# A change to a kernel

A Trainium2 kernel in raw Bass. Each change is traced through the code before it is run; then its result is given, and at the end why.

## The inputs

From the reference program:

~~~python
kernel_name = 'mk_seq_preln_d1_jaxref_r8_246a9d'
~~~

The reference program's inputs, by name, type and shape:

~~~text
L0_attn_x: float32 [4, 256, 256]
L0_attn_w_attn: float32 [256, 768]
L0_attn_b_attn: float32 [768]
L0_attn_w_proj: float32 [256, 256]
L0_attn_b_proj: float32 [256]
L0_ffn_router_w: float32 [64, 256]
L0_ffn_w1: float32 [64, 96, 256]
L0_ffn_v1: float32 [64, 96, 256]
L0_ffn_w2: float32 [64, 96, 256]
~~~

## The kernel

This version passes the check below. Parts that the changes do not touch are left out, as marked.

~~~python
from contextlib import ExitStack
import concourse.bass as bass
from concourse import mybir
F32 = mybir.dt.float32
BF16 = mybir.dt.bfloat16
F16 = mybir.dt.float16
U32 = mybir.dt.uint32
ALU = mybir.AluOpType
ACT = mybir.ActivationFunctionType
AX = mybir.AxisListType
P = 128
B, T, C = 4, 256, 256
H, D = 16, 16
E, TOPK, F, CAP = 64, 8, 96, 32
KC = C // P
HT = T // P
NT = B * HT
HG = 8
NU = B * H // HG
PARTS = [(0, 0), (0, 1), (1, 0), (1, 1), (0, 2), (2, 0)]
KP = D * len(PARTS)
EPS = 1e-5
SCALE = D ** -0.5
MASKED = -1e30
EG = P // CAP
NG = E // EG
ROW = C + E
NTOK = B * T
TS = P // B
FINISH = [2, 3, 0, 1]
W2S = 9
PIECES = 6
STP = 3
WARM_UP = 11
BATCH = {"project": lambda s: (s - 4) // 2 if s % 2 == 0 and s >= 4 else None,
         "router": lambda s: (s - 5) // 2 if s % 2 and s >= 5 else None,
         "weights": lambda s: (s - 6) // 2 if s % 2 == 0 and s >= 6 else None}
N_PACK = 1 + len(PARTS) + sum(pq > pk for pq, pk in PARTS)
ATTN_CONSTS = 2
MOE_CONSTS = 5 + NG // 2
ALWAYS = 3
MORE = 4
AHEAD = 4
def misc_schedule():
    order = []
    for s in range(NU):
        if s:
            order.append(("negmax", s - 1))
        if BATCH["router"](s) is not None:
            order += [("xt", BATCH["router"](s)), ("logits", BATCH["router"](s))]
        if BATCH["project"](s) is not None:
            order.append(("proj", BATCH["project"](s)))
    order += [("negmax", NU - 1), ("proj", B - 2), ("xt", B - 2), ("logits", B - 2), ("proj", B - 1), ("xt", B - 1),
              ("logits", B - 1)]
    return {use: n for n, use in enumerate(order)}
def build(nc, x, wqk, bqk, wv, bv, wproj, bproj, rwt, w13, w2, out):
    with ExitStack() as ctx:
        ent = ctx.enter_context
        def sb(name, shape, dt):
            return ent(nc.sbuf_tensor(name, shape, dt))
        def sem(name):
            return ent(nc.semaphore(name))
        x_sb = sb("x_sb", [P, NT, C], F32)
        id32 = sb("id32", [P, P], F32)
        id16 = sb("id16", [P, P], BF16)
        causal = sb("causal", [P, P], BF16)
        before = sb("before", [P, 7, P], BF16)
        ones = sb("ones", [P, 4 * P], BF16)
        zero16 = sb("zero16", [P, P], BF16)
        need = sb("need", [E, 1], F32)
        need_at = sb("need_at", [E, HT * B], F32)
        digit = sb("digit", [1, 2, NG // 2], F32)
        past = sb("past", [1, 2, 2, NG // 2], F32)
        reach_f = sb("reach_f", [1, 2], F32)
        reach_i = sb("reach_i", [1, 2], U32)
        spread = sb("spread", [E, NG, P], BF16)
        tokid = sb("tokid", [P, NTOK], F16)
        w_proj = sb("w_proj", [P, KC, C], F32)
        w_rt = sb("w_rt", [P, KC, E], F32)
        b_v = sb("b_v", [P, C], F32)
        b_proj = sb("b_proj", [P, C], F32)
        b_qk = sb("b_qk", [P, 4], F32)
        stats = sb("stats", [P, B, HT, 6], F32)
        mv = sb("mv", [P, B, HT, 2], F32)
        ve = sb("ve", [P, B, HT], F32)
        rstd = sb("rstd", [P, B, HT], F32)
        mhalf = sb("mhalf", [P, HT], F32)
        sel = sb("sel", [P, NT, E], BF16)
        slot_c = sb("slot_c", [P, 2], F32)
        pc = sb("pc", [P, EG], F32)
        eq4 = sb("eq4", [P, EG], F32)
        cnt = sb("cnt", [P, HT, NG], F32)
        tok_n = sb("tok_n", [P, NG], F32)
# ... lines 94 to 115 left out
        def place(name, shape, dt, offset=None):
            n = size[dt]
            for d in shape[1:]:
                n *= d
            n = (n + 31) // 32 * 32
            if offset is None:
                offset = at[0]
                at[0] += n
                assert at[0] <= top, (name, at[0], top)
            return nc.alloc_sbuf_tensor_at(name, shape, dt, offset=offset)
        rows_at = at[0]
        rows = place("rows", [P, NT, ROW], F32)
        x_tok = nc.alloc_sbuf_tensor_at("x_tok", [P, NT, C], F32, offset=rows_at)
        W13B, W2B = EG * KC * 2 * F * 4, EG * C * 4
        w13_at, w2_at = {}, {}
# ... lines 131 to 137 left out
        vz_at = at[0]
        vz = place("vz", [P, NT, H, 32], F32)
        for n in range(4):
            w2_at[5 + n] = vz_at + n * W2B
# ... lines 142 to 149 left out
        res = place("res", [P, 2, 4, T], F32)
        a_end = at[0] = max(at[0], a_at + 5 * W13B + W2B)
        free_chunks = min(3, (top - a_end) // W13B)
        for n in range(5):
# ... lines 154 to 176 left out
        xrow = nc.dram_tensor("xrow", [NTOK, ROW], F32, kind="Internal").ap()
        ps = [ent(nc.psum_tensor(f"pair{n}", [P, 1024], F32)) for n in range(4)]
        def bank(n):
            return ps[n // 2][:, (n % 2) * 512:(n % 2) * 512 + 512]
# ... lines 181 to 183 left out
        ones_ready, slotc_ready = sem("ones_ready"), sem("slotc_ready")
        v_ones, id_ready, attn_const, moe_const = sem("v_ones"), sem("id_ready"), sem("attn_const"), sem("moe_const")
        var_ready, rstd_ready, xn_ready = sem("var_ready"), sem("rstd_ready"), sem("xn_ready")
        xt_ps, xt_ready = sem("xt_ps"), sem("xt_ready")
# ... lines 188 to 202 left out
        rows_out = [sem(f"rows_out{b}") for b in range(B)]
        need_ready, need_ps, need_in, x_tok_in, zero_ready = (sem("need_ready"), sem("need_ps"), sem("need_in"),
                                                              sem("x_tok_in"), sem("zero_ready"))
        cum_ps, cumc_dve, cumc_act = sem("cum_ps"), sem("cumc_dve"), sem("cumc_act")
        spread_ps, count_dve, count_act, tok_ready = (sem("spread_ps"), sem("count_dve"), sem("count_act"),
# ... lines 208 to 215 left out
        tokn_ready = sem("tokn_ready")
        hot_ready, comb_ps, fin_ready, out_done = sem("hot_ready"), sem("comb_ps"), sem("fin_ready"), sem("out_done")
        dve_step = sem("dve_step")
        pool_step = sem("pool_step")
        MISC = misc_schedule()
        misc = bank(7)
        up_bank, down_bank = bank(4), bank(5)
        def pv_bank(u):
            return bank(6 if u < NU - 1 else 0)
        def rank_bank(g, half):
            return bank((2 if g < AHEAD and g % 2 else 6) + half)
        N_SMALL = 4 * 16
        q_of = lambda b, g, h, lo, hi, k: pack[b][0:k, h, 0, g, lo:hi]
# ... lines 229 to 231 left out
        def _(sp):
            def load_w13(g):
                sp.dma_start(w13_sb[g][:, :, :, :], w13[g]).then_inc(w13_in[g], 16)
            def load_w2(g):
                sp.dma_start(w2_sb[g % W2S][:, :, :], w2[g]).then_inc(w2_in[g], 16)
            def load_x(b):
                sp.dma_start(x_sb[:, b::B, :], x[b].rearrange("(h p) c -> p h c", p=P)).then_inc(x_in[b], 16)
            load_x(0)
            sp.dma_start(w_qk[:, :, :], wqk.rearrange("(k p) n -> p k n", p=P)).then_inc(wqk_in, 16)
# ... lines 241 to 253 left out
            for b in range(B):
                pair = spl[:, b % 2, :, :]
                for n, (pq, pk) in enumerate(PARTS):
                    if n == 0:
                        sp.wait_ge(h_ready, 4 * (b + 1))
                    if n == 1:
                        sp.wait_ge(m_ready, b + 1)
                    if n == 4:
                        sp.wait_ge(l_ready, b + 1)
                    dst = pack[b][n * D:(n + 1) * D, :, :, :, :]
                    iq, ik = 2 * pq, 2 * pk + 1
                    if ik > iq:
                        sp.dma_start(dst.rearrange("d h a g t -> d h (a g t)"),
                                     pair[:, iq:ik + 1:ik - iq, :]).then_inc(packed[b], 16)
                    else:
                        sp.dma_start(dst[:, :, 0, :, :].rearrange("d h g t -> d h (g t)"),
                                     pair[:, iq, :]).then_inc(packed[b], 16)
                        sp.dma_start(dst[:, :, 1, :, :].rearrange("d h g t -> d h (g t)"),
                                     pair[:, ik, :]).then_inc(packed[b], 16)
                if b < 3:
                    load_w13(b)
            late = list(range(3, 8))
            for s in range(1, 2 * B + 6):
                if s <= NU:
                    u = s - 1
                    sp.wait_ge(misc_free, MISC["negmax", u] + 1)
                    sp.dma_start(pack[u // 2][KP:KP + 2, :, 0, u % 2, :], nmt[:, u % 2, :])\
                      .then_inc(negrow_in[u % 2], 16)
                if s == 1:
                    for b in range(B):
                        sp.wait_ge(packed[b], 16 * N_PACK)
                    sp.wait_ge(l_ready, B)
                    sp.wait_ge(v_ready, HT * B)
                if late:
                    load_w13(late.pop(0))
                    if not late:
                        load_w2(0)
                for b in range(B):
                    if s == 2 * b + 4:
                        sp.wait_ge(st_ps, STP * (2 * b + 2))
                        load_w13(8 + 2 * b)
                        load_w13(9 + 2 * b)
                        load_w2(1 + b)
                    if s == 2 * b + 7:
                        sp.wait_ge(rows_ready, HT * (b + 1))
                        sp.dma_start(xrow.rearrange("(h s b) c -> b s h c", b=B, h=HT)[b],
                                     rows[:, b::B, :]).then_inc(rows_out[b], 16)
                if s == 2 * B + 4:
                    sp.wait_ge(pv_ps, NU)
                    for n in range(5, W2S):
                        load_w2(n)
            for b in range(B):
                sp.wait_ge(rows_out[b], 16)
            for b in range(B):
                for j in range(NT // HT):
                    sp.dma_start(x_tok[TS * b:TS * (b + 1), j::NT // HT, :],
                                 x_sb[TS * j:TS * (j + 1), b::B, :]).then_inc(x_tok_in, 16)
            for g in range(W2S, NG):
                sp.wait_ge(down_ps, g - W2S + 1)
                load_w2(g)
            for n, pair in enumerate(FINISH):
                sp.wait_ge(fin_ready, n + 1)
                for k in (2 * pair, 2 * pair + 1):
                    sp.dma_start(out[:, k * TS:(k + 1) * TS, :], x_tok[:, k, :]).then_inc(out_done, 16)
            sp.wait_ge(out_done, 16 * NT)
        @block.gpsimd
        def _(pool):
            steps = [0]
            def link(ins):
                steps[0] += 1
                ins.then_inc(pool_step, 1)
                pool.wait_ge(pool_step, steps[0])
            link(pool.memset(id32[:, :], 0.0))
            pool.affine_select(out=id32[:, :], in_=id32[:, :], compare_op=ALU.not_equal, fill=1.0, base=0,
                               pattern=[[-1, P]], channel_multiplier=1).then_inc(id_ready, 1)
            link(pool.memset(mhalf[:, :], -0.5))
            def pow_rstd(b, ready, done):
                pool.wait_ge(ready, b + 1)
                pool.tensor_tensor(out=rstd[:, b, :], in0=ve[:, b, :], in1=mhalf[:, :],
                                   op=ALU.pow).then_inc(done, 1)
            for b in range(B - 1):
                pow_rstd(b, var_ready, rstd_ready)
                if b == 0:
                    pool.memset(vz[:, 0::B, :, D:], 1.0).then_inc(v_ones, 1)
            for b in range(B):
                pool.wait_ge(m_ready, b + 1)
                if b >= 2:
                    pool.wait_ge(packed[b - 2], 16 * N_PACK)
                pool.tensor_tensor(out=spl[:, b % 2, 4:6, :].rearrange("p a n -> p (a n)"),
                                   in0=res[:, b % 2, :, :].rearrange("p m t -> p (m t)"),
                                   in1=spl[:, b % 2, 2:4, :].rearrange("p a n -> p (a n)"),
                                   op=ALU.subtract).then_inc(l_ready, 1)
                if b == 0:
                    pow_rstd(B - 1, var_ready, rstd_ready)
                    for n in range(1, B):
                        pool.memset(vz[:, n::B, :, D:], 1.0).then_inc(v_ones, 1)
                pool.wait_ge(xn_ready, HT * (b + 1))
                if b == 0:
                    pool.wait_ge(small_in, N_SMALL)
                for t in range(HT):
                    pool.tensor_tensor(out=x_sb[:, t * B + b, :], in0=x_sb[:, t * B + b, :], in1=b_proj[:, :],
                                       op=ALU.add).then_inc(xb_ready, 1)
                if b == 1:
                    link(pool.memset(id16[:, :], 0.0))
                    pool.affine_select(out=id16[:, :], in_=id16[:, :], compare_op=ALU.not_equal, fill=1.0, base=0,
                                       pattern=[[-1, P]], channel_multiplier=1).then_inc(attn_const, 1)
                    link(pool.memset(causal[:, :], 0.0))
                    pool.affine_select(out=causal[:, :], in_=causal[:, :], compare_op=ALU.is_ge, fill=MASKED, base=0,
                                       pattern=[[-1, P]], channel_multiplier=1).then_inc(attn_const, 1)
            def causal_zero(n):
                pool.wait_ge(exp_done, n + 1)
                buf, j = n % (2 * STP), n % STP
                v = pt[:, buf, :].rearrange("p (h t) -> p h t", t=T if j < 2 else P)[:, :, 0:P]
                pool.affine_select(out=v, in_=v, compare_op=ALU.is_ge, fill=0.0, base=0,
                                   pattern=[[0, 4 if j < 2 else 8], [1, P]], channel_multiplier=-1)\
                    .then_inc(causal_done, 1)
            def moe_consts(part):
                if part == 0:
                    link(pool.memset(before[:, :, :], 1.0))
                    pool.affine_select(out=before[:, 0:3, :], in_=before[:, 0:3, :], compare_op=ALU.is_gt, fill=0.0,
                                       base=0, pattern=[[0, 3], [1, P]], channel_multiplier=-1).then_inc(moe_const, 1)
                    pool.affine_select(out=before[:, 3:7, :], in_=before[:, 3:7, :], compare_op=ALU.is_ge, fill=0.0,
                                       base=0, pattern=[[0, 4], [1, P]], channel_multiplier=-1).then_inc(moe_const, 1)
                elif part == 1:
                    link(pool.memset(spread[:, :, :], 0.0))
                elif part == 2:
                    pool.affine_select(out=spread[:, :, :].rearrange("e g (q c) -> e g q c", q=EG),
                                       in_=spread[:, :, :].rearrange("e g (q c) -> e g q c", q=EG),
                                       compare_op=ALU.not_equal, fill=1.0, base=0,
                                       pattern=[[-EG, NG], [-1, EG], [0, CAP]], channel_multiplier=1)\
                        .then_inc(moe_const, 1)
                elif part == 3:
                    pool.iota(tokid[:, :].rearrange("p (k b s) -> p k b s", k=NT, b=B),
                              pattern=[[P, NT], [1, B], [B, TS]], base=0, channel_multiplier=0,
                              allow_small_or_imprecise_dtypes=True).then_inc(moe_const, 1)
                elif part == 4:
                    pool.memset(zero16[:, :], 0.0).then_inc(zero_ready, 1)
                    for n in range(NG // 2):
                        pool.memset(digit[:, :, n], 4.0 ** n).then_inc(moe_const, 1)
                    link(pool.memset(eq4[:, :], 1.0))
                    link(pool.affine_select(out=eq4[:, :], in_=eq4[:, :], compare_op=ALU.is_ge, fill=0.0, base=0,
                                            pattern=[[-CAP, EG]], channel_multiplier=1))
                    link(pool.affine_select(out=eq4[:, :], in_=eq4[:, :], compare_op=ALU.is_ge, fill=0.0,
                                            base=CAP - 1, pattern=[[CAP, EG]], channel_multiplier=-1))
                    link(pool.iota(pc[:, :], pattern=[[-CAP, EG]], base=0, channel_multiplier=1,
                                   allow_small_or_imprecise_dtypes=True))
                    pool.tensor_tensor(out=pc[:, :], in0=pc[:, :], in1=eq4[:, :], op=ALU.mult)\
                        .then_inc(moe_const, 1)
            for s in range(1, NU):
                if s == 2:
                    causal_zero(0)
                if s >= 2:
                    causal_zero(STP * (s - 2) + 1)
                    causal_zero(STP * (s - 2) + 2)
                if s > 1:
                    causal_zero(STP * (s - 1))
                if BATCH["project"](s) is not None:
                    pow_rstd(BATCH["project"](s), var2_ready, rstd2_ready)
                if s >= 3:
                    moe_consts(s - 3)
            for n in range(STP * (NU - 2) + 1, STP * NU - 1):
                causal_zero(n)
            pow_rstd(B - 2, var2_ready, rstd2_ready)
            causal_zero(STP * NU - 1)
            pow_rstd(B - 1, var2_ready, rstd2_ready)
            def gather(g):
                if g % 2 == 0:
                    pool.wait_ge(tok_ready, g // 2 + 1)
                if g == 0:
                    for b in range(B):
                        pool.wait_ge(rows_out[b], 16)
                if g >= 4:
                    pool.wait_ge(xg_ps, g - 3)
                    pool.wait_ge(gate_ready, g - 3)
                pool.indirect_dma_start(out=grow[:, g % 4, :], out_offset=None, in_=xrow,
                                        in_offset=bass.IndirectOffsetOnAxis(ap=tok_i[:, g:g + 1], axis=0))\
                    .then_inc(row_in[g % 4], 16)
            for g in range(NG):
                gather(g)
        @block.scalar
        def _(act):
            def copy_xt(b):
                act.wait_ge(xt_ps, b + 1)
                if b >= 2:
                    act.wait_ge(v_ps, b - 1)
                act.activation(xnt[:, b % 2, :, :].rearrange("p k t -> p (k t)"), bank(b % 2),
                               ACT.Copy).then_inc(xt_ready, 1)
            copy_xt(0)
# ... lines 442 to 455 left out
            def exp_piece(n):
                act.wait_ge(st_ps, n + 1)
                if n >= 2 * STP:
                    act.wait_ge(pv_ps, n // STP - 1)
                act.activation(pt[:, n % (2 * STP), :], ps[1 + n % 2][:, :], ACT.Exp).then_inc(exp_done, 1)
            def copy_negmax(u):
                act.wait_ge(misc_ps, MISC["negmax", u] + 1)
                if u >= 2:
                    act.wait_ge(negrow_in[u % 2], 16 * (u // 2))
                act.activation(nmt[:, u % 2, :], misc[0:2 * HG, 0:P].bitcast(BF16), ACT.Copy).then_inc(misc_free, 1)
            def copy_yv(u):
                act.wait_ge(pv_ps, u + 1)
                if u:
                    act.wait_ge(yv_ps, u)
                act.activation(yv[:, :, :].rearrange("p a t -> p (a t)"), pv_bank(u), ACT.Copy).then_inc(yv_ready, 1)
            def copy_yt(u):
                act.wait_ge(yt_ps, u + 1)
                if u >= 4:
                    act.wait_ge(misc_ps, MISC["proj", u // 2 - 2] + 1)
                act.activation(y_t[:, u // 2 % 2, u % 2, :], pv_bank(u)[:, 0:T], ACT.Copy).then_inc(yt_ready, 1)
            def copy_xn2(b):
                act.wait_ge(misc_ps, MISC["xt", b] + 1)
                act.activation(xt2[:, :, :].rearrange("p k t -> p (k t)"), misc[:, :], ACT.Copy).then_inc(misc_free, 1)
            def copy_logits(b):
                act.wait_ge(misc_ps, MISC["logits", b] + 1)
                if b:
                    act.wait_ge(sel_ready, b)
                    act.wait_ge(e_ready, 2 * HT * b)
                act.activation(lg[:, :, :].rearrange("p t e -> p (t e)"), misc[:, 0:HT * E],
                               ACT.Copy).then_inc(misc_free, 1)
            def router_exps(b):
                act.wait_ge(negm_ready, b + 1)
                if b:
                    act.wait_ge(rows_ready, HT * b)
                for t in range(HT):
                    act.activation(e8[:, t, :], m8[:, t, :], ACT.Exp, bias=negm[:, t:t + 1],
                                   accum_out=wsum[:, t:t + 1]).then_inc(e_ready, 1)
                    act.activation(ee[:, t, :], lg[:, t, :], ACT.Exp, bias=negm[:, t:t + 1]).then_inc(e_ready, 1)
            for s in range(1, NU):
# ... lines 495 to 512 left out
                if s >= 2:
                    copy_yv(s - 2)
                if router is not None and s < NU - 1:
                    router_exps(router)
            exp_piece(STP * (NU - 2) + 1)
# ... lines 518 to 533 left out
            def count(g):
                act.wait_ge(spread_ps, HT * (g + 1))
                if g:
                    act.wait_ge(count_act, g)
                act.activation(junk[:, 1, :], rank_bank(g, 1), ACT.Sign, bias=slot_c[:, 1:2], scale=-1.0,
                               accum_out=cnt[:, 1, g:g + 1]).then_inc(count_act, 1)
# ... lines 540 to 544 left out
            for g in range(NG):
# ... lines 546 to 561 left out
                if g >= 2:
                    act.wait_ge(comb_ps, g - 1)
                act.activation(y3[:, g % 2, 0, :], down_bank[:, 0:C], ACT.Copy,
                               scale=gate[:, g:g + 1]).then_inc(yh_ready, 1)
        @block.tensor
        def _(pe):
            def transpose_x(b):
                pe.wait_ge(xn_ready, HT * (b + 1))
                if b == 0:
                    pe.wait_ge(id_ready, 1)
                if b >= 2:
                    pe.wait_ge(xt_ready, b - 1)
                for t in range(HT):
                    for k in range(KC):
                        mm = pe.transpose(bank(b % 2)[:, k * T + t * P:k * T + (t + 1) * P],
                                          xn[:, b, t, k * P:(k + 1) * P], id32[:, :])
                mm.then_inc(xt_ps, 1)
            def qk(b):
                pe.wait_ge(xt_ready, b + 1)
                if b == 0:
                    pe.wait_ge(scaled, 2)
                if b >= 2:
                    pe.wait_ge(r_ready, 4 * (b - 1))
                for m in range(4):
                    for k in range(KC):
                        mm = pe.matmul(ps[1 + b % 2][:, m * T:(m + 1) * T], w_qk[:, k, m * P:(m + 1) * P],
                                       xnt[:, b % 2, k, :], start=(k == 0), stop=(k == KC - 1))
                mm.then_inc(qk_ps, 1)
            def v(b):
                if b == 0:
                    pe.wait_ge(wv_in, 16)
                if b >= 2:
                    pe.wait_ge(v_ready, HT * (b - 1))
                for t in range(HT):
                    for k in range(KC):
                        mm = pe.matmul(bank(6 + b % 2)[:, t * C:(t + 1) * C], xnt[:, b % 2, k, t * P:(t + 1) * P],
                                       w_v[:, k, :], start=(k == 0), stop=(k == KC - 1))
                mm.then_inc(v_ps, 1)
            def keep_clock(n, unused):
                for _ in range(n):
                    pe.matmul(bank(unused), ones[:, 0:P], ones[:, :], start=True, stop=True)
            pe.wait_ge(ones_ready, 1)
            keep_clock(WARM_UP, 7)
# ... lines 605 to 610 left out
            def scores(u, p):
                b, g, n = u // 2, u % 2, PIECES * u + p
                if n == 0:
                    pe.wait_ge(attn_const, ATTN_CONSTS)
                    pe.wait_ge(xt_ready, B)
                if p == 0 and g == 0:
                    pe.wait_ge(packed[b], 16 * N_PACK)
                if n >= 2:
                    pe.wait_ge(max_done, n - 1)
                nh, w, qt = (4, P, 0) if p < 2 else (2, T, 1)
                h0 = 4 * p if p < 2 else 2 * (p - 2)
                o = bank(p % 2).rearrange("q (h k) -> q h k", k=w)
                pe.matmul(o[:, :, w - P:w], id16[:, :], causal[:, :].unsqueeze(1).to_broadcast([P, nh, P]),
                          start=True, stop=False, skip_group_check=True)
                for h in range(nh):
                    mm = pe.matmul(o[:, h, :], q_of(b, g, h0 + h, qt * P, (qt + 1) * P, KP),
                                   k_of(b, g, h0 + h, 0, w, KP), start=False, stop=(h == nh - 1),
                                   skip_group_check=True)
                mm.then_inc(s_ps, 1)
            def negmax(u):
                pe.wait_ge(nmp_ready, u + 1)
                misc_wait("negmax", u)
                o = misc[0:2 * HG, 0:P].bitcast(BF16)
                for t in range(HT):
                    mm = pe.transpose(o[:, t * P:(t + 1) * P],
                                      nmp[:, u % 2, t, :, :].rearrange("p a h -> p (a h)"), id16[:, :])
                mm.then_inc(misc_ps, 1)
            def misc_wait(kind, n):
                if MISC[kind, n]:
                    pe.wait_ge(misc_free, MISC[kind, n])
                else:
                    pe.wait_ge(v_ready, HT * B)
            def scores_t(u, j):
# ... lines 644 to 652 left out
                if j < 2:
                    for h in range(4):
                        mm = pe.matmul(o[:, h * T:(h + 1) * T], k_of(b, g, 4 * j + h, 0, P, KP + 2),
                                       q_of(b, g, 4 * j + h, 0, T, KP + 2), start=True, stop=True)
                else:
                    for h in range(HG):
                        mm = pe.matmul(o[:, h * P:(h + 1) * P], k_of(b, g, h, P, T, KP + 2),
                                       q_of(b, g, h, P, T, KP + 2), start=True, stop=True)
                mm.then_inc(st_ps, 1)
            def pv(u):
# ... lines 663 to 667 left out
                elif u == NU - 1:
                    pe.wait_ge(max_done, PIECES * NU)
                else:
                    pe.wait_ge(yt_ready, u)
                for half in range(2):
                    for kt in range(HT):
                        for q in range(4):
                            h = 4 * half + q
                            buf = STP * u + (half if kt == 0 else 2)
                            n = T if kt == 0 else P
                            c0 = (q if kt == 0 else h) * n
                            mm = pe.matmul(pv_bank(u)[32 * q:32 * q + 32, half * T + kt * P:(half + 1) * T],
                                           vz[:, kt * B + b, HG * g + h, :], pt[:, buf % (2 * STP), c0:c0 + n],
                                           start=(half == 0 and kt == 0), stop=(half == 1 and kt == 1),
                                           skip_group_check=True)
                mm.then_inc(pv_ps, 1)
            def queries_on_partitions(u):
                pe.wait_ge(yv_ready, u + 1)
                for t in range(HT):
                    for half in range(2):
                        mm = pe.transpose(pv_bank(u)[:, t * T + half * P:t * T + (half + 1) * P],
                                          yv[:, half, t * P:(t + 1) * P], id32[:, :])
                mm.then_inc(yv_ps, 1)
            def dims_on_partitions(u):
                pe.wait_ge(yn_ready, u + 1)
                for t in range(HT):
                    mm = pe.transpose(pv_bank(u)[:, t * P:(t + 1) * P],
                                      yn[:, t * HG:(t + 1) * HG, :].rearrange("p h d -> p (h d)"), id32[:, :])
                mm.then_inc(yt_ps, 1)
            def project(b, t):
                if t == 0:
                    pe.wait_ge(yt_ready, 2 * b + 2)
                    misc_wait("proj", b)
                for k in range(KC):
                    mm = pe.matmul(misc[:, t * C:(t + 1) * C], y_t[:, b % 2, k, t * P:(t + 1) * P],
                                   w_proj[:, k, :], start=(k == 0), stop=(k == KC - 1))
                if t == HT - 1:
                    mm.then_inc(misc_ps, 1)
            def transpose_xn2(b):
                pe.wait_ge(xn2_ready, HT * (b + 1))
                misc_wait("xt", b)
                for t in range(HT):
                    for k in range(KC):
                        mm = pe.transpose(misc[:, k * T + t * P:k * T + (t + 1) * P],
                                          rows[:, t * B + b, k * P:(k + 1) * P], id32[:, :])
                mm.then_inc(misc_ps, 1)
            def logits(b):
                misc_wait("logits", b)
                for t in range(HT):
                    for k in range(KC):
                        mm = pe.matmul(misc[:, t * E:(t + 1) * E], xt2[:, k, t * P:(t + 1) * P], w_rt[:, k, :],
                                       start=(k == 0), stop=(k == KC - 1))
                mm.then_inc(misc_ps, 1)
            def ranks(b):
                pe.wait_ge(sel_ready, b + 1)
                if b == 0:
                    pe.wait_ge(moe_const, MOE_CONSTS)
                    pe.wait_ge(max_done, PIECES * NU)
                    pe.wait_ge(yt_ready, NU)
                in_order = before[:, 3 - b:7 - b, :].rearrange("p a t -> p (a t)")
                for half, tile, r in [(0, b, in_order), (1, b, ones[:, :]), (1, B + b, in_order)]:
                    mm = pe.matmul(bank(half)[0:E, :], sel[:, tile, :], r, start=(b == 0 and tile == b),
                                   stop=(b == B - 1 and r is in_order))
                    if b == B - 1 and r is in_order:
                        mm.then_inc(cum_ps, 1)
            for s in range(NU):
# ... lines 734 to 771 left out
            project(B - 2, 0)
            project(B - 2, 1)
            scores_t(NU - 1, 1)
            scores_t(NU - 1, 2)
            pv(NU - 2)
            pe.wait_ge(max_done, PIECES * NU)
            keep_clock(3, 1)
            queries_on_partitions(NU - 2)
            keep_clock(2, 1)
            pv(NU - 1)
            dims_on_partitions(NU - 2)
            transpose_xn2(B - 2)
            queries_on_partitions(NU - 1)
            logits(B - 2)
            dims_on_partitions(NU - 1)
            project(B - 1, 0)
            project(B - 1, 1)
            for b in range(B - 1):
                ranks(b)
            pe.wait_ge(exp_done, STP * NU)
            keep_clock(6, 4)
            transpose_xn2(B - 1)
            keep_clock(4, 4)
            logits(B - 1)
            keep_clock(7, 4)
            ranks(B - 1)
            keep_clock(4, 4)
            def spread_ranks(g):
                if AHEAD > g >= 2:
                    pe.wait_ge(count_dve, g - 1)
                    pe.wait_ge(count_act, g - 1)
                elif g >= AHEAD:
                    pe.wait_ge(count_act, g)
                for half in range(HT):
                    pe.matmul(rank_bank(g, half), spread[:, g, :], cumc[:, half * 512:(half + 1) * 512],
                              start=True, stop=True).then_inc(spread_ps, 1)
            pe.wait_ge(cumc_dve, 1)
            pe.wait_ge(cumc_act, 1)
            pe.wait_ge(misc_free, len(MISC))
            for g in range(AHEAD):
                spread_ranks(g)
            def transpose_rows(g):
                pe.wait_ge(row_in[g % 4], 16 * (g // 4 + 1))
                if g:
                    pe.wait_ge(hh_ready, g)
                for k in range(KC):
                    mm = pe.transpose(up_bank[:, k * P:(k + 1) * P], grow[:, g % 4, k * P:(k + 1) * P], id32[:, :])
                mm.then_inc(xg_ps, 1)
            def part(g, n, tiles):
                for t in tiles:
                    mm = pe.matmul(bank(t // 2)[:, (t % 2) * C:(t % 2 + 1) * C], onehot[:, g % 2, t * P:(t + 1) * P],
                                   y3[:, g % 2, n, :], start=False, stop=(g == NG - 1 and n == 2),
                                   skip_group_check=True)
                    if n == 2 and t < ALWAYS and (t == ALWAYS - 1 or g == NG - 1):
                        mm.then_inc(comb_ps, 1)
            def combine(g, n):
                if n == 0:
                    pe.wait_ge(hot_ready, g + 1)
                    pe.wait_ge(yh_ready, g + 1)
                elif n == 1:
                    pe.wait_ge(ym_ready, g + 1)
                else:
                    pe.wait_ge(yl_ready, g + 1)
                    word, place = reach[g // (NG // 2)], 4 ** (g % (NG // 2))
                    with pe.If((word & 3 * place) > 0):
                        for m in range(3):
                            part(g, m, range(ALWAYS, MORE))
                        with pe.If((word & 2 * place) > 0):
                            for m in range(3):
                                part(g, m, range(MORE, NT))
                part(g, n, range(ALWAYS))
            pe.wait_ge(need_ready, 1)
            pe.transpose(bank(0)[0:1, 0:E], need[:, :], id32[0:E, 0:E]).then_inc(need_ps, 1)
            pe.wait_ge(count_dve, AHEAD)
            pe.wait_ge(count_act, AHEAD)
            pe.wait_ge(zero_ready, 1)
            for n in (2, 3, 1):
                pe.matmul(bank(n), zero16[:, :], ones[:, :], start=True, stop=False, skip_group_check=True)
            keep_clock(6, 4)
            transpose_rows(0)
            for g in range(NG + 1):
                if g < NG:
                    pe.wait_ge(xg_ready, g + 1)
                    pe.wait_ge(w13_in[g], 16)
                    for k in range(KC):
                        for q in range(EG):
                            mm = pe.matmul(up_bank[q * CAP:(q + 1) * CAP, 0:2 * F],
                                           xgt[:, g % 2, k, q * CAP:(q + 1) * CAP], w13_sb[g][:, q, k, :],
                                           start=(k == 0), stop=(k == KC - 1))
                    mm.then_inc(up_ps, 1)
                    if g + AHEAD < NG:
                        spread_ranks(g + AHEAD)
                if g:
                    combine(g - 1, 0)
                if g < NG:
                    pe.wait_ge(hh_ready, g + 1)
                    if g:
                        pe.wait_ge(yr_ready, g)
                    pe.transpose(down_bank[0:F, 0:P], hh[:, :], id32[:, :]).then_inc(ht_ps, 1)
                if g:
                    combine(g - 1, 1)
                if g + 1 < NG:
                    transpose_rows(g + 1)
                if g < NG:
                    pe.wait_ge(ht_ready, g + 1)
                    pe.wait_ge(w2_in[g], 16)
                    for q in range(EG):
                        mm = pe.matmul(down_bank[q * CAP:(q + 1) * CAP, 0:C], ht[:, g % 2, q * CAP:(q + 1) * CAP],
                                       w2_sb[g % W2S][:, q, :], start=True, stop=True)
                    mm.then_inc(down_ps, 1)
                if g == 0:
                    pe.wait_ge(need_in, 1)
                    pe.matmul(bank(0), zero16[:, :], ones[:, :], start=True, stop=False, skip_group_check=True)
                    reach = [pe.value_load(reach_i[0:1, w:w + 1]) for w in range(2)]
                if g:
                    combine(g - 1, 2)
        @block.vector
        def _(dve):
            steps = [0]
            def link(ins):
                steps[0] += 1
                ins.then_inc(dve_step, 1)
                dve.wait_ge(dve_step, steps[0])
            def moments(b):
                for t in range(HT):
                    ins = dve.bn_stats(stats[:, b, t, :], x_sb[:, t * B + b, :])
                    if t == HT - 1:
                        link(ins)
                for t in range(HT):
                    ins = dve.bn_aggr(mv[:, b, t, :], stats[:, b, t, :])
                    if t == HT - 1:
                        link(ins)
                return dve.tensor_scalar(ve[:, b, :], mv[:, b, :, 1], EPS, None, ALU.add)
            def moments1(b):
                dve.wait_ge(x_in[b], 16)
                moments(b).then_inc(var_ready, 1)
            def norm1(b):
                dve.wait_ge(rstd_ready, b + 1)
                for t in range(HT):
                    dve.tensor_scalar(xn[:, b, t, :], x_sb[:, t * B + b, :], mv[:, b, t, 0:1],
                                      rstd[:, b, t:t + 1], ALU.subtract, ALU.mult).then_inc(xn_ready, 1)
            dve.memset(ones[:, :], 1.0).then_inc(ones_ready, 1)
# ... lines 914 to 942 left out
            def row_max(u, p):
                n = PIECES * u + p
                dve.wait_ge(s_ps, n + 1)
                w, qt = (P, 0) if p < 2 else (T, 1)
                h0, nh = (4 * p, 4) if p < 2 else (2 * (p - 2), 2)
                dve.tensor_reduce(nm[:, u % 2, qt, h0:h0 + nh], bank(p % 2).rearrange("q (h k) -> q h k", k=w),
                                  AX.X, ALU.max, negate=True).then_inc(max_done, 1)
            def negmax_parts(u):
                dve.wait_ge(max_done, PIECES * (u + 1))
                if u >= 2:
                    dve.wait_ge(misc_ps, MISC["negmax", u - 2] + 1)
                link(dve.tensor_copy(nmp[:, u % 2, :, 0, :], nm[:, u % 2, :, :]))
                dve.tensor_tensor(nmp[:, u % 2, :, 1, :], nm[:, u % 2, :, :], nmp[:, u % 2, :, 0, :],
                                  ALU.subtract).then_inc(nmp_ready, 1)
            def over_sums(u):
                dve.wait_ge(yv_ps, u + 1)
                if u == NU - 1:
                    dve.wait_ge(yt_ps, u)
                y = pv_bank(u).rearrange("p (h a) -> p h a", a=2 * D)
                link(dve.reciprocal(rden[:, :].unsqueeze(2), y[:, :, D:D + 1]))
                dve.tensor_tensor(yn[:, :, :], y[:, :, 0:D], rden[:, :].unsqueeze(2).to_broadcast([P, HT * HG, D]),
                                  ALU.mult).then_inc(yn_ready, 1)
            def residual(b):
                dve.wait_ge(misc_ps, MISC["proj", b] + 1)
                dve.wait_ge(xb_ready, HT * (b + 1))
                dve.tensor_tensor(x_sb[:, b::B, :], misc.rearrange("p (t c) -> p t c", t=HT), x_sb[:, b::B, :],
                                  ALU.add).then_inc(misc_free, 1)
                dve.wait_ge(misc_free, MISC["proj", b] + 1)
                moments(b).then_inc(var2_ready, 1)
            def norm2(b):
                dve.wait_ge(rstd2_ready, b + 1)
                for t in range(HT):
                    dve.tensor_scalar(rows[:, t * B + b, 0:C], x_sb[:, t * B + b, :], mv[:, b, t, 0:1],
                                      rstd[:, b, t:t + 1], ALU.subtract, ALU.mult).then_inc(xn2_ready, 1)
            def choose(b):
                dve.wait_ge(misc_free, MISC["logits", b] + 1)
                if b:
                    dve.wait_ge(e_ready, 2 * HT * b)
                dve.max(m8[:, 0, :], lg[:, 0, :])
                link(dve.max(m8[:, 1, :], lg[:, 1, :]))
                dve.tensor_scalar(negm[:, :], m8[:, :, 0], -1.0, None, ALU.mult).then_inc(negm_ready, 1)
                dve.match_replace(lr[:, 0, :], m8[:, 0, :], lg[:, 0, :], -3.0e38)
                link(dve.match_replace(lr[:, 1, :], m8[:, 1, :], lg[:, 1, :], -3.0e38))
                dve.tensor_tensor(sel[:, b::B, :], lr[:, :, :], lg[:, :, :], ALU.not_equal).then_inc(sel_ready, 1)
            def expert_weights(b):
                dve.wait_ge(e_ready, 2 * HT * (b + 1))
                dve.wait_ge(sel_ready, b + 1)
                link(dve.reciprocal(wrec[:, :], wsum[:, :]))
                for t in range(HT):
                    dve.scalar_tensor_tensor(out=rows[:, t * B + b, C:ROW], in0=ee[:, t, :], scalar=wrec[:, t:t + 1],
                                             in1=sel[:, t * B + b, :], op0=ALU.mult,
                                             op1=ALU.mult).then_inc(rows_ready, 1)
# ... lines 995 to 1015 left out
            over_sums(NU - 2)
            dve.wait_ge(moe_const, MOE_CONSTS)
            link(dve.tensor_reduce(slot_c[:, 0:1], pc[:, :], AX.X, ALU.add))
            dve.tensor_scalar(slot_c[:, 1:2], slot_c[:, 0:1], 0.5, None, ALU.add).then_inc(slotc_ready, 1)
# ... lines 1020 to 1026 left out
            def count(g):
                dve.wait_ge(spread_ps, HT * g + 1)
                if g:
                    dve.wait_ge(count_dve, g)
                dve.tensor_scalar(junk[:, 0, :], rank_bank(g, 0), slot_c[:, 0:1], 0.0, ALU.is_le, ALU.add,
                                  accum_out=cnt[:, 0, g:g + 1]).then_inc(count_dve, 1)
            def tokens(g):
                dve.wait_ge(count_act, g + 2)
                dve.wait_ge(count_dve, g + 2)
                both = cnt[:, 0, g:g + 2]
                link(dve.scalar_tensor_tensor(out=both, in0=cnt[:, 1, g:g + 2], scalar=0.5, in1=both,
                                              op0=ALU.mult, op1=ALU.add))
                dve.tensor_scalar(tok_i[:, g:g + 2], both, NTOK / 4, NTOK - 1.0, ALU.add, ALU.min)\
                    .then_inc(tok_ready, 1)
                dve.tensor_scalar(tok_n[:, g:g + 2], both, NTOK / 4, None, ALU.add).then_inc(tokn_ready, 1)
            def later_tokens(g):
                dve.wait_ge(count_act, g + 2)
                dve.tensor_scalar(tok_n[:, g:g + 2], cnt[:, 1, g:g + 2], 0.5, NTOK / 2, ALU.mult, ALU.add)\
                    .then_inc(tokn_ready, 1)
                dve.wait_ge(tokn_ready, g // 2 + 1)
                dve.tensor_scalar(tok_i[:, g:g + 2], tok_n[:, g:g + 2], NTOK - 1.0, None, ALU.min)\
                    .then_inc(tok_ready, 1)
            def token_tiles_needed():
                dve.wait_ge(cumc_act, 1)
                dve.wait_ge(cumc_dve, 1)
                ends = cumc[:, :].rearrange("e (h b j s) -> e h b j s", h=HT, b=B, s=TS)[:, :, B - 1, :, TS - 1]
                dve.tensor_scalar(need_at[:, :].rearrange("e (h j) -> e h j", h=HT), ends, float(CAP), 0.0,
                                  ALU.is_lt, ALU.add, accum_out=need[:, :]).then_inc(need_ready, 1)
            def reach_of_slot_tiles():
                dve.wait_ge(need_ps, 1)
                link(dve.tensor_reduce(past[:, 0, :, :], bank(0)[0:1, 0:E].rearrange("p (w g q) -> p w g q", w=2, q=EG),
                                       AX.X, ALU.max))
                link(dve.scalar_tensor_tensor(out=past[:, 1, :, :], in0=past[:, 0, :, :], scalar=float(MORE), in1=digit[:, :, :],
                                              op0=ALU.is_ge, op1=ALU.mult))
                link(dve.scalar_tensor_tensor(out=past[:, 0, :, :], in0=past[:, 0, :, :], scalar=float(ALWAYS), in1=digit[:, :, :],
                                              op0=ALU.is_ge, op1=ALU.mult))
                link(dve.tensor_tensor(past[:, 0, :, :], past[:, 0, :, :], past[:, 1, :, :], ALU.add))
                link(dve.tensor_reduce(reach_f[:, :], past[:, 0, :, :], AX.X, ALU.add))
                dve.tensor_scalar(reach_i[:, :], reach_f[:, :], 0.0, None, ALU.add).then_inc(need_in, 1)
            dve.wait_ge(cum_ps, 1)
            dve.tensor_scalar(cumc[:, 0:512], bank(0)[0:E, :], 2.0 * CAP, None, ALU.min).then_inc(cumc_dve, 1)
            for g in range(AHEAD):
                count(g)
                if g % 2:
                    tokens(g - 1)
                if g == 1:
                    token_tiles_needed()
            reach_of_slot_tiles()
            def take_rows(g):
                dve.wait_ge(row_in[g % 4], 16 * (g // 4 + 1))
                link(dve.tensor_tensor(g4[:, :], grow[:, g % 4, C + EG * g:C + EG * (g + 1)], eq4[:, :], ALU.mult))
                dve.tensor_reduce(gate[:, g:g + 1], g4[:, :], AX.X, ALU.add).then_inc(gate_ready, 1)
                dve.wait_ge(xg_ps, g + 1)
                if g >= 2:
                    dve.wait_ge(up_ps, g - 1)
                dve.tensor_copy(xgt[:, g % 2, :, :].rearrange("p k t -> p (k t)"), up_bank[:, 0:KC * P])\
                    .then_inc(xg_ready, 1)
            def third_part(g):
                dve.wait_ge(ym_ready, g + 1)
                dve.tensor_tensor(y3[:, g % 2, 2, :], yr[:, :], y3[:, g % 2, 1, :], ALU.subtract)\
                    .then_inc(yl_ready, 1)
            take_rows(0)
            for g in range(NG):
                dve.wait_ge(sil_ready, g + 1)
                if g:
                    dve.wait_ge(ht_ps, g)
                dve.tensor_tensor(hh[:, :], up_bank[:, F:2 * F], sil[:, :], ALU.mult).then_inc(hh_ready, 1)
                if g:
                    third_part(g - 1)
                dve.wait_ge(tokn_ready, g // 2 + 1)
                if g >= 2:
                    dve.wait_ge(comb_ps, g - 1)
                dve.tensor_scalar(onehot[:, g % 2, :], tokid[:, :], tok_n[:, g:g + 1], None, ALU.is_equal)\
                    .then_inc(hot_ready, 1)
                if g + 1 < NG:
                    take_rows(g + 1)
                dve.wait_ge(yh_ready, g + 1)
                if g:
                    dve.wait_ge(yl_ready, g)
                dve.scalar_tensor_tensor(out=yr[:, :], in0=down_bank[:, 0:C], scalar=gate[:, g:g + 1],
                                         in1=y3[:, g % 2, 0, :], op0=ALU.mult, op1=ALU.subtract)\
                    .then_inc(yr_ready, 1)
                dve.wait_ge(yr_ready, g + 1)
                dve.tensor_copy(y3[:, g % 2, 1, :], yr[:, :]).then_inc(ym_ready, 1)
                if g % 2 and g + AHEAD < NG:
                    later_tokens(g + AHEAD - 1)
            third_part(NG - 1)
            dve.wait_ge(x_tok_in, 16 * NT * B // HT)
            for n, pair in enumerate(FINISH):
                dve.wait_ge(comb_ps, NG + max(0, n - 1))
                dve.tensor_tensor(x_tok[:, 2 * pair:2 * pair + 2, :], bank(pair).rearrange("p (t c) -> p t c", t=2),
                                  x_tok[:, 2 * pair:2 * pair + 2, :], ALU.add).then_inc(fin_ready, 1)
_INS = ["x", "wqk", "bqk", "wv", "bv", "wproj", "bproj", "rwt", "w13", "w2"]
def kernel(L0_attn_x, L0_attn_w_attn, L0_attn_b_attn, L0_attn_w_proj, L0_attn_b_proj, L0_ffn_router_w, L0_ffn_w1,
           L0_ffn_v1, L0_ffn_w2):
    import numpy as np
    import concourse.bacc as bacc
    from concourse.bass_utils import run_bass_kernel_spmd
    def a(v):
        return np.ascontiguousarray(v)
    qk = np.asarray(L0_attn_w_attn)[:, :2 * C].reshape(C, 2, 2, HG, D).transpose(0, 1, 2, 4, 3).reshape(C, 2 * C)
    bqk = np.asarray(L0_attn_b_attn)[:2 * C].reshape(4, HG, D).transpose(2, 1, 0).reshape(P, 4)
    w1 = np.asarray(L0_ffn_w1).reshape(NG, EG, F, KC, P)
    v1 = np.asarray(L0_ffn_v1).reshape(NG, EG, F, KC, P)
    w13 = np.concatenate([w1, v1], axis=2).transpose(0, 4, 1, 3, 2)
    w2 = np.asarray(L0_ffn_w2).reshape(NG, EG, F, C).transpose(0, 2, 1, 3)
    host = {
        "x": a(L0_attn_x), "wqk": a(qk), "bqk": a(bqk), "wv": a(np.asarray(L0_attn_w_attn)[:, 2 * C:]),
        "bv": a(np.asarray(L0_attn_b_attn)[2 * C:]), "wproj": a(L0_attn_w_proj), "bproj": a(L0_attn_b_proj),
        "rwt": a(np.asarray(L0_ffn_router_w).T), "w13": a(w13), "w2": a(w2),
    }
    nc = bacc.Bacc("TRN2", target_bir_lowering=False, num_devices=1)
    args = [nc.dram_tensor(f"in_{n}", host[n].shape, mybir.dt.from_np(host[n].dtype), kind="ExternalInput").ap()
            for n in _INS]
    out = nc.dram_tensor("out_0", (B, T, C), F32, kind="ExternalOutput").ap()
    build(nc, *args, out)
    r = run_bass_kernel_spmd(nc, [{f"in_{n}": host[n] for n in _INS}], core_ids=[0])
    return r.results[0]["out_0"]
~~~

## The check

Each version is built for the chip and then run in the instruction-level simulator with its race detector on. The run must end, and the outputs must be finite and agree with the reference within bounds. A version can fail by a data race, a semaphore race, a deadlock, NaN or inf, wrong values, a read of memory that it has not written, or a refusal by the build. The simulator fills memory that was never written with NaN and refuses most reads of bytes that still belong to an earlier tile.

## Change 1, to the kernel above

~~~diff
--- before.py
+++ after.py
@@ -27,7 +27,8 @@
 ROW = C + E
 NTOK = B * T
 TS = P // B
-FINISH = [2, 3, 0, 1]
+FINISH = [2, 3, 1, 0]
+APART = 1
 W2S = 9
 PIECES = 6
 STP = 3
@@ -37,7 +38,7 @@
          "weights": lambda s: (s - 6) // 2 if s % 2 == 0 and s >= 6 else None}
 N_PACK = 1 + len(PARTS) + sum(pq > pk for pq, pk in PARTS)
 ATTN_CONSTS = 2
-MOE_CONSTS = 5 + NG // 2
+MOE_CONSTS = 4 + NT // 2 + NG // 2
 ALWAYS = 3
 MORE = 4
 AHEAD = 4
@@ -305,17 +306,25 @@
             for b in range(B):
                 sp.wait_ge(rows_out[b], 16)
             for b in range(B):
-                for j in range(NT // HT):
-                    sp.dma_start(x_tok[TS * b:TS * (b + 1), j::NT // HT, :],
-                                 x_sb[TS * j:TS * (j + 1), b::B, :]).then_inc(x_tok_in, 16)
+                for k in range(NT):
+                    first, step = (TS * k, 1) if k // 2 == APART else (2 * TS * (k // 2) + k % 2, 2)
+                    sp.dma_start(x_tok[b::B, k, :],
+                                 x_sb[first % P:first % P + step * (TS - 1) + 1:step, first // P * B + b, :])\
+                        .then_inc(x_tok_in, 16)
             for g in range(W2S, NG):
                 sp.wait_ge(down_ps, g - W2S + 1)
                 load_w2(g)
             for n, pair in enumerate(FINISH):
                 sp.wait_ge(fin_ready, n + 1)
-                for k in (2 * pair, 2 * pair + 1):
-                    sp.dma_start(out[:, k * TS:(k + 1) * TS, :], x_tok[:, k, :]).then_inc(out_done, 16)
-            sp.wait_ge(out_done, 16 * NT)
+                rows_out_of = out[:, 2 * TS * pair:2 * TS * (pair + 1), :]
+                if pair == APART:
+                    for j in range(2):
+                        sp.dma_start(rows_out_of[:, TS * j:TS * (j + 1), :].rearrange("b s c -> s b c"),
+                                     x_tok[:, 2 * pair + j, :]).then_inc(out_done, 16)
+                else:
+                    sp.dma_start(rows_out_of.rearrange("b (s j) c -> s b (j c)", j=2),
+                                 x_tok[:, 2 * pair:2 * pair + 2, :].rearrange("p j c -> p (j c)")).then_inc(out_done, 16)
+            sp.wait_ge(out_done, 16 * (NT // 2 + 1))
         @block.gpsimd
         def _(pool):
             steps = [0]
@@ -383,9 +392,11 @@
                                        pattern=[[-EG, NG], [-1, EG], [0, CAP]], channel_multiplier=1)\
                         .then_inc(moe_const, 1)
                 elif part == 3:
-                    pool.iota(tokid[:, :].rearrange("p (k b s) -> p k b s", k=NT, b=B),
-                              pattern=[[P, NT], [1, B], [B, TS]], base=0, channel_multiplier=0,
-                              allow_small_or_imprecise_dtypes=True).then_inc(moe_const, 1)
+                    for pair in range(NT // 2):
+                        tile, step = (TS * B, B) if pair == APART else (B, 2 * B)
+                        pool.iota(tokid[:, 2 * P * pair:2 * P * (pair + 1)].rearrange("p (j s b) -> p j s b", j=2, b=B),
+                                  pattern=[[tile, 2], [step, TS], [1, B]], base=2 * P * pair, channel_multiplier=0,
+                                  allow_small_or_imprecise_dtypes=True).then_inc(moe_const, 1)
                 elif part == 4:
                     pool.memset(zero16[:, :], 0.0).then_inc(zero_ready, 1)
                     for n in range(NG // 2):
@@ -1111,7 +1122,7 @@
                 if g % 2 and g + AHEAD < NG:
                     later_tokens(g + AHEAD - 1)
             third_part(NG - 1)
-            dve.wait_ge(x_tok_in, 16 * NT * B // HT)
+            dve.wait_ge(x_tok_in, 16 * NT * B)
             for n, pair in enumerate(FINISH):
                 dve.wait_ge(comb_ps, NG + max(0, n - 1))
                 dve.tensor_tensor(x_tok[:, 2 * pair:2 * pair + 2, :], bank(pair).rearrange("p (t c) -> p t c", t=2),
~~~

### Trace

1. The hunks in order.
 - Constants: `FINISH` goes from `[2, 3, 0, 1]` to `[2, 3, 1, 0]`, and `APART = 1` is new.
 - `MOE_CONSTS` goes from `5 + NG // 2` to `4 + NT // 2 + NG // 2`.
 - Loads of `x_tok` from `x_sb` on sp: 32 DMAs instead of 16, with partition-strided access patterns, semaphore `x_tok_in`.
 - Stores of `x_tok` to `out`: one DMA per pair, two for pair 1, final wait `16 * (NT // 2 + 1)` on `out_done`.
 - Pool part 3: four `iota` calls over 256 columns of `tokid`, each incrementing `moe_const`.
 - Vector: `x_tok_in` wait becomes `16 * NT * B`. The finish loop over banks 2, 3, 1, 0 keeps its `comb_ps` wait text.

2. Constants: NT = 4*2 = 8, NG = 64/4 = 16, TS = 32. The `moe_const` increments are 2 in part 0, 1 in part 2, 4 in part 3 and 8 + 1 in part 4, a total of 16. The new constant is 4 + 4 + 8 = 16. Parts 0 to 4 run at s = 3 to 7, inside `range(1, NU)` with NU = 8. `ranks` on the tensor engine and the `slot_c` code on the vector engine both wait for all 16, so no partial count is used there.

3. Does `tokid` hold the right numbers? `before` is strict in planes 0 to 2 and inclusive in planes 3 to 6. With slice `3 - b:7 - b`, ranks therefore count earlier positions first and lower batches next, which is token number 4*position + batch. For pair 0 the iota gives 4j + 8s + b, so position j + 2s. For pair 1 it gives 256 + 128j + 4s + b, so position 64 + 32j + s. For pair 3, j = 1, s = 31, b = 3 it gives 768 + 4 + 248 + 3 = 1023. Every integer up to 1023 is exact in F16. Each call writes 256 columns as (2, 32, 4), and the four calls cover 1024. The numbering holds.

4. Do the `x_tok` rows match those columns? Column s*4 + b of a tile is output partition 4s + b, and `x_tok[b::B, k, :]` selects partitions b, b+4, and so on, 32 of them. For k = 0: `first` = 0, step 2, `x_sb[0:63:2, b, :]`, positions 2s. For k = 2: `first` = 64, step 1, `x_sb[64:96, b, :]`. For k = 7: `first` = 2*32*3 + 1 = 193, so partition 65, slice 65:128:2, slot 4 + b. The last partition is 127, in bounds. All three agree with step 3. Partitions are stepped only in dim 0 on both sides, which is what the DMA rule of the Trainium skill's "DMA: Bandwidth & Descriptors" demands.

5. Are the loads safe and counted? `x_tok` lies over `rows`, and sp waits for every `rows_out[b]` first, so the earlier readers have finished. The `rows_out` DMAs follow `rows_ready`, which follows `norm2` and `residual`, so `x_sb` is final. There are 4 * 8 = 32 loads, each adding 16, or 512. The vector wait is 16*8*4 = 512, the full total, so no subset of completions can meet it.

6. Do the stores place rows correctly? For pairs 0, 2 and 3, `"b (s j) c -> s b (j c)"` gives [32, 4, 512] in DRAM. The source is [128, 512] with partition 4s + b and j before c. Positions 64*pair + 2s + j land in contiguous order, since j steps by C. For pair 1 each j stores [32, 4, 256] from 128 partitions. Element counts match, 65536 and 32768. DMAs number 3 + 2 = 5, and the final wait is 16*5 = 80. Every row of `out` is named once.

7. Does skipping of tiles still fit? Tiles 0 to 2 always run. Tile 3 is conditional on reach 3 and tiles 4 to 7 on reach 4. `token_tiles_needed` measures ends every 32 positions. Tiles 0 and 1 together hold positions 0 to 63, tile 2 holds 64 to 95, tile 3 holds 96 to 127, and 4 to 7 hold 128 to 255. Interleaving inside pairs 2 and 3 stays within one all-or-nothing group, so no needed tile is skipped.

8. The finish order needs its counts. The producer is:
 `if n == 2 and t < ALWAYS and (t == ALWAYS - 1 or g == NG - 1): mm.then_inc(comb_ps, 1)`.
 For g = 0 to 14, only t = 2 increments, giving 15. For g = 15, `part(g, 2, range(ALWAYS))` increments after t = 0 (16), t = 1 (17) and t = 2 (18). Tile t writes `bank(t // 2)`: tiles 0 and 1 in bank 0, tile 2 in the left half of bank 1. The conditional tiles 3 to 7 are issued before t = 0.

9. The consumer is `dve.wait_ge(comb_ps, NG + max(0, n - 1))`, giving 16, 16, 17, 18.
 - n = 0, pair 2, value 16: matmuls complete in program order, as the Trainium skill's "TensorE: Matmul & The Clock Gate" states, so tiles 4 and 5 are done.
 - n = 1, pair 3, value 16: tiles 6 and 7 are done likewise.
 - n = 2, pair 1, value 17: tile 3 is done, but 17 is the increment of tile 1. Tile 2 needs 18.
 - n = 3, pair 0, value 18: more than enough.

10. Does anything else order the bank 1 read at n = 2 after tile 2's last matmul? The matmul is `part(15, 2, ...)` at t = 2, writing `bank(1)[:, 0:256]` from `onehot` and `y3`. The vector reads all of `bank(1)`. Between its `comb_ps` waits, the vector has only `x_tok_in`, met by sp DMAs that depend on `rows_out`, and its own adds for pairs 2 and 3. `third_part(NG - 1)` precedes that matmul and is its input. `fin_ready` has only sp as reader. No tensor instruction follows with a signal other than the 18th increment, which the vector awaits only at n = 3. The bank 1 read and the tile 2 write are unordered.

11. Could time hide it? Two vector adds of 512 columns run before the read, so the last matmul would usually have landed and values could be right. That is duration, not an order. A write and a read of the same PSUM bytes by two engines remain, and "PSUM — Partial Sum Buffer" in the Trainium skill makes the same-bank case a collision error. The old order paired 17 with bank 0 and 18 with bank 1, so the reorder swapped exactly these.

12. Weighing: token numbering, counts, shapes and stores close. The left-out lines of `scores_t` play no part. One fault remains, the vector's read of bank 1 under `comb_ps >= 17` against the tensor engine's last tile 2 matmul, present on every schedule as a missing order. The forecast is that the race detector reports a data race on bank 1, ahead of any value comparison.

Verdict before the run: it fails with a data race (chance of passing: 4 in 100).

### Result

The version failed with a data race.

~~~text
PsumBankConflict: PSUM bank conflict (core 0): DVE READ(pair0) and the earlier PE WRITE(pair0) both use PSUM bank 1, partitions 0-31, and nothing orders them: the earlier instruction is PE instruction #1114 and engine DVE is only synchronized with PE instructions through #1113.
Prior Instruction I-2847 :  PE Matmult out=[dt.float32@pair0_set+512:[[1024, 128], [1, 256]]] in=[dt.bfloat16@y3_96_set+1280:[[1536, 128], [1, 256]], dt.bfloat16@onehot_90_set+1280:[[2048, 128], [1, 128]]] start_tensor_calc=False stop_tensor_calc=True tile_size=(128, 128) tile_position=(0, 0)  update:S[comb_ps]++1
Current Instruction I-3620 : DVE TensorTensor wait:S[comb_ps]>=17 out=[dt.float32@x_tok_50_set+512:[[2048, 128], [1, 512]]] in=[dt.float32@pair0_set+512:[[1024, 128], [1, 512]], dt.float32@x_tok_50_set+512:[[2048, 128], [1, 512]]] op=AluOpType.add  update:S[fin_ready]++1
~~~

## Trying a fix

Steps 8 to 10 of the trace already found this: PE instruction #1114 is the tile 2 matmul carrying the 18th `comb_ps` increment, while DVE instruction I-3620 reads `pair0_set+512`, bank 1, after only 17. Pair 1 must wait for 18, whatever place it takes in `FINISH`.

~~~diff
--- before.py
+++ after.py
@@ -1125,5 +1125,5 @@
             dve.wait_ge(x_tok_in, 16 * NT * B)
             for n, pair in enumerate(FINISH):
-                dve.wait_ge(comb_ps, NG + max(0, n - 1))
+                dve.wait_ge(comb_ps, NG + (2 if pair == 1 else 1 if pair == 0 else 0))
                 dve.tensor_tensor(x_tok[:, 2 * pair:2 * pair + 2, :], bank(pair).rearrange("p (t c) -> p t c", t=2),
                                   x_tok[:, 2 * pair:2 * pair + 2, :], ALU.add).then_inc(fin_ready, 1)
~~~

The waits become 16, 16, 18, 17 for pairs 2, 3, 1, 0. Pair 1 now follows tile 2's last matmul, and pair 0 follows tile 1's and comes after the 18 in the vector queue. The producer reaches 18 and does not depend on the finish, so no deadlock is added. `FINISH` and the five stores stay. The remaining risk is a fault in the new numbering, loads or stores, hidden until now; steps 3 to 7 of the trace argue against one. Chance of passing: 93 in 100.

The patched version passed the check.

The pass confirms that bank 1 is now read after the eighteenth increment, and that the new numbering, loads and stores agree with the reference in the simulator; the patched version was not run on a chip. The patch cures the fault and keeps `FINISH`. The overlap that it removes, of pair 1's add with tile 2's last matmul, is the fault itself. Pair 0's own wait is already met by then. No other printed wait needs mending.

## Why change 1 failed

The deciding rule, that two engines' accesses to one bank must be ordered, comes from the message. The Trainium skill's "PSUM — Partial Sum Buffer" supports it: two engines in one bank and quadrant at once collide. Before the change, the order `[2, 3, 0, 1]` put pair 1 last, so the position in the list gave it the full count.

On a chip the order is equally missing. Two vector adds of 512 columns precede the read and only two 256-column matmuls must finish, so the write likely lands first (not run). Harm is unclear.

The trace in hindsight. Steps 8 to 10 decided it. Step 10 is false in "Between its `comb_ps` waits, the vector has only `x_tok_in`": that wait stands before the first `comb_ps` wait of the finish loop, and between the waits of that loop are only the adds. The finding does not depend on it. The recounts of 16 `moe_const` increments, 512 for `x_tok_in` and 80 for `out_done` hold. The patched version keeps the new numbering, loads and stores, so its pass settles those doubts in the simulator.

To carry over. When a list that sets the order of consumers is permuted and each wait value comes from the position in the list, recompute for each entry the value that covers the last write to what that entry reads; for PSUM, the last write to its bank.
